# A change to a kernel

A Trainium2 kernel in raw Bass. Each change is traced through the code before it is run; then its result is given, and at the end why.

## The inputs

From the reference program:

~~~python
kernel_name = 'mk_gnn_preln_d4_gnn_r8_a6dd3f'
~~~

The reference program's inputs, by name, type and shape:

~~~text
x: float32 [6250, 64]
src: int32 [200000]
dst: int32 [200000]
edge_attr_16: float32 [200000, 16]
edge_attr_32: float32 [200000, 32]
L0_gnn_W_msg: float32 [2, 144, 128]
L0_gnn_b_msg: float32 [2, 128]
L0_gnn_W_ih: float32 [2, 192, 128]
L0_gnn_W_hh: float32 [2, 192, 64]
L0_gnn_b_ih: float32 [2, 192]
L0_gnn_b_hh: float32 [2, 192]
L1_gnn_W1: float32 [64, 128]
L1_gnn_b1: float32 [128]
L1_gnn_W2: float32 [128, 64]
L1_gnn_b2: float32 [64]
L2_gnn_W_l: float32 [64, 64]
L2_gnn_b_l: float32 [64]
L2_gnn_W_r: float32 [64, 64]
L2_gnn_W_e: float32 [16, 64]
L2_gnn_b_e: float32 [64]
L3_gnn_W1: float32 [64, 160]
L3_gnn_b1: float32 [64]
L3_gnn_W2: float32 [64, 64]
L3_gnn_b2: float32 [64]
L3_gnn_w_ih: float32 [192, 64]
L3_gnn_w_hh: float32 [192, 64]
L3_gnn_b_ih: float32 [192]
L3_gnn_b_hh: float32 [192]
~~~

## The kernel

This version passes the check below. Parts that the changes do not touch are left out, as marked.

~~~python
import concourse.bass as bass
from concourse import mybir
from contextlib import ExitStack
P = 128
N = 6250
E = 200000
H = 64
F16, F32 = 16, 32
NT = -(-N // P)
TB = 4
NB = -(-NT // TB)
NTP = NB * TB
CH = -(-E // P)
CHE = CH + 12
CHP = 13 * P
PAD_DST = 8191
GC = 6
TH = 3
GMAX = (CH + GC) * 171 >> 10
NG = -(-CH // GC)
# ... lines 21 to 23 left out
PAD_C = NG * GC
NV = NG - 1 + NT
VW = 320
VB = VW // 4 - 1
GL = NG + 3
FAR = 4096.0
SC = 6
SMAX = -(-(CH + 1) // (2 * SC))
RAW = 2 * 2 * SC
RBG = 4
RBLK = RBG * RAW
RBMAX = -(-SMAX // RBG)
EPS = 1e-5
DW = 8
WT = P // DW
NW = NT * WT
WL = 16
# ... lines 41 to 47 stand in the diff
NTQ = (NT + 3) // 4
CHB = CH + 5
DENSE = 4
ONES_F = 0x42600000
SHIFTED_F = 0x42000000
GWMAX = -(-(CH + GW) // GW)
TC = NT * P
E16W = F16 + 1
HX = H + 2 + E16W
SCALE = 8.0
BIG_BITS = 0x40404040
f32 = mybir.dt.float32
bf16 = mybir.dt.bfloat16
f16 = mybir.dt.float16
f8 = mybir.dt.float8e4
i32 = mybir.dt.int32
# ... lines 64 to 68 left out
ds = bass.ds
def gnn(nc, D, out):
    with ExitStack() as ctx:
        def sb(name, shape, dt=f32):
            return ctx.enter_context(nc.sbuf_tensor(name, shape, dt))
# ... lines 74 to 87 left out
        amat = [a.bitcast(f8).rearrange("p (s d) -> p s d", d=P) for a in amat_w]
# ... lines 89 to 93 left out
        ored = hsp_odd[:, 0:TC // 4].bitcast(i32)
# ... lines 95 to 99 left out
        x_flat = x[:, :, :].rearrange("p t f -> p (t f)")
        h = sb("h", [P, NTP, H])
        aux = h
        h_flat = h[:, :, :].rearrange("p t f -> p (t f)")
        deg = sb("deg", [P, NTP])
        mu = sb("mu", [P, NTP])
        rstd = sb("rstd", [P, NTP])
        dinv = sb("dinv", [P, NTP])
        rcnt = sb("rcnt", [P, NTP])
        has = sb("has", [P, NTP])
        src_i = sb("src_i", [P, CHP], i32)
        dst_s = sb("dst_s", [P, CHP], i16)
# ... lines 112 to 119 stand in the diff
        neg_base = sb("neg_base", [P, NTP])
        pcol_i = sb("pcol_i", [P, 1], i32)
        pcol = sb("pcol", [P, 1])
        tbase = sb("tbase", [P, NTP])
        ident = sb("ident", [P, P])
        ident_h = sb("ident_h", [P, P], bf16)
        ones_c = sb("ones_c", [P, 1])
        zrow_h = sb("zrow_h", [1, WC], bf16)
        zeros = sb("zeros", [P, RBLK])
        pwf = sb("pwf", [P, 2])
        pw = sb("pw", [P, 2], bf16)
        pw_i = sb("pw_i", [P, 4], i32)
        W = {k: sb("sb_" + k, list(a.shape)) for k, a in D.items() if k[0] == "w"}
        scr = sb("scr", [P, 3 * CHP])
        hsp = [a.bitcast(bf16).rearrange("p (t f) -> p t f", f=3 * H) for a in (scr[:, 0:NT * 3 * H // 2], hsp_odd)]
        raw = scr[:, 0:2 * CHP]
        cidx_i = scr[:, 0:CHP].bitcast(i32)
        cidx = scr[:, 2 * CHP:3 * CHP]
# ... lines 138 to 142 left out
        stat_w = sb("stat_w", [P, VW * 5 + GL])
        eparts = stat_w[:, 0:6 * SC * E16W].rearrange("p (b k j f) -> p b k j f", b=2, k=3, j=SC)
        eparts_h = stat_w[:, 0:6 * SC * E16W].bitcast(bf16).rearrange(
            "p (b k j f w) -> p b k j f w", b=2, k=3, j=SC, w=2)[:, :, :, :, :, 1]
        otile = stat_w[:, 6 * SC * E16W:6 * SC * E16W + P * SC].bitcast(bf16).rearrange("p (b d j) -> p b d j", b=2, j=SC)
        visit_tab = stat_w[0:1, 0:VW * 5].bitcast(i32).rearrange("o (b a w) -> o b a w", a=5, w=4)
        group_tab = stat_w[0:1, VW * 5:VW * 5 + GL].bitcast(i32)
        ge_visit = stat_w[:, 0:VW // 2].bitcast(bf16)
        ge_here = stat_w[:, VW // 2:VW].bitcast(bf16)
        vcol = sb("vcol", [P, 4])
        vcol_h = sb("vcol_h", [P, 2], bf16)
        itiles = sb("itiles", [P, P, SC], i16)
        rowp = scr[0:1, 0:2 * P].rearrange("o (p a) -> o p a", a=2)
        rowf = scr[0:1, 2 * P:6 * P].rearrange("o (a p) -> o a p", p=P)
        rowg = scr[0:1, 10 * P:14 * P + 8].rearrange("o (a p) -> o a p", p=P + 2)[:, :, 0:P + 1]
        rowi = scr[0:1, 6 * P:10 * P].bitcast(i32).rearrange("o (a p) -> o a p", p=P)
        cand = sb("cand", [P, TB, H])
        dif = sb("dif", [P, TB, H])
        cand_flat = cand[:, :, :].rearrange("p t f -> p (t f)")
        dif_flat = dif[:, :, :].rearrange("p t f -> p (t f)")
        bp = [2 * (TC // 4)]
        def build_part(width):
            bp[0] += width
            assert bp[0] <= CHE * E16W
            return arena[:, bp[0] - width:bp[0]]
        src_words = build_part(CHB * NTQ).bitcast(i32).rearrange("p (c k) -> p c k", k=NTQ)
# ... lines 169 to 183 stand in the diff
        dsub_f = lokey
        dsel = dst_word[:, :, 0].bitcast(i32)
        bound_words = [a[:, k * (NW // 2):(k + 1) * (NW // 2)] for a, n in ((scr, 8), (stat_w, 4), (late, 4)) for k in range(n)]
        bounds = [a.bitcast(bf16) for a in bound_words]
        edges = x_flat[:, NT * RBLK // 2:NT * RBLK // 2 + NW // 2].bitcast(f16)
        first_row = late[0:1, 0:NW]
        end_row = late[0:1, NW:2 * NW]
        rkey_i = cand_flat[:, 0:RBLK].bitcast(i32)
        rkey = cand_flat[:, RBLK:2 * RBLK]
        rsel = dif_flat[:, 0:RBLK]
        rexp = dif_flat[:, RBLK:2 * RBLK]
# ... lines 195 to 200 left out
        cidx0 = sb("cidx0", [P, RBMAX])
        last_i = sb("last_i", [P, NTP], i32)
        lp = [0]
        def late_part(width):
            lp[0] += width
            assert lp[0] <= 2 * CHP
            return late[:, lp[0] - width:lp[0]]
# ... lines 208 to 211 left out
        low_b = late_part(CHP // 2).bitcast(bf16)
        low_i = late[:, CHP // 2:CHP // 2 + CHP].bitcast(i32)
        row_g = late[0:1, CHP // 2 + CHP:CHP // 2 + CHP + VW]
        edge_used = [0]
        def edge_part(width):
            edge_used[0] += width
            assert edge_used[0] <= 3 * CHP
            return scr[:, edge_used[0] - width:edge_used[0]]
# ... lines 220 to 239 left out
        idx_st = sb("idx_st", [P, GC], i32)
# ... lines 241 to 243 left out
        hT_odd = late[0:HX, 0:TB * P]
# ... lines 245 to 260 left out
        bank_w = [ps_z[0], ps_z[1], ps_t, ps_a]
# ... lines 262 to 265 left out
        low_dram = nc.dram_tensor("low_dram", (CHP * P,), bf16).ap()
# ... lines 267 to 277 left out
        s_wsem = sem("s_wsem")
        s_keys = sem("s_keys")
        s_woh = [sem(f"s_woh{i}") for i in range(GS)]
        s_win = sem("s_win")
        s_winf = [sem(f"s_winf{i}") for i in range(GF)]
# ... lines 283 to 369 left out
        def bc(ap2, n):
            return ap2.unsqueeze(2).broadcast_to([ap2.shape[0], ap2.shape[1], n])
        def first_chunk(eng, lo, g, size=GC, last=CH + GC - 1):
            return nc.s_assert_within(eng.snap(lo + g * size), 0, last, skip_runtime_bounds_check_because=
                                      "the last group starts at or below this chunk")
        def visits(eng, block, first, last):
            lim = [(1, NG), (0, PAD_C), (0, NT - 1), (0, NT - 1), (0, PAD_C)]
# ... lines 377 to 379 left out
            vals = [nc.s_assert_within(r, *lim[first + k // 4], skip_runtime_bounds_check_because="the counts bound it")
# ... lines 381 to 386 left out
                for m, regs in enumerate(visits(eng, i, first, last)):
                    visit(None, m, *regs)
            for n0 in (NV // 4 * 4 - 4, NV // 4 * 4):
                for m, regs in enumerate(visits(eng, n0 // 4, first, last)):
                    if n0 + m < NV:
                        visit(n0 + m, m, *regs)
        def load_windows(eng, t, first):
            _, vals = nc.values_load_multi_w_load_instructions(
                win_tab[0:1, ds(t, 1), first:2, :].rearrange("o t a w -> o (t a w)"), engines=[eng.engine],
                min_val=0, max_val=CH, skip_runtime_bounds_check_because="chunk numbers and counts")
            lim = [(0, CH - 1), (0, GWMAX - 1)][first:]
            vals = [nc.s_assert_within(r, *lim[k // WT], skip_runtime_bounds_check_because="the search bounds it")
# ... lines 399 to 405 stand in the diff
                min_val=0, max_val=NT * GMAX, skip_runtime_bounds_check_because="chunk numbers and counts")
            return [nc.s_assert_within(vals[k - k0], *lim[k], skip_runtime_bounds_check_because="the search bounds it")
                    for k in which]
        consts = [k for k in D if k[0] == "w"]
        n_load = len(consts)
        dst_cm = arena[:, 0:13 * P].bitcast(i32)
        consts = [k for k in D if k[0] == "w"]
        n_load = len(consts)
        SPLIT = [(0, 13), (13, 26), (26, 39), (39, NT)]
        PT_B = 8
        PT_SPLIT = [(0, PT_B * TB), (PT_B * TB, NT)]
        block = ctx.enter_context(nc.Block())
        @block.sync
        def _(sp):
# ... lines 420 to 483 left out
            def group(g, r, landed):
                if isinstance(g, int) and not AHEAD <= g < NG - RING + AHEAD:
                    pass
                else:
                    done = sp.value_load(group_tab[0:1, ds(g - AHEAD, 1)], min_val=1, max_val=NV)
                    sp.wait_ge(s_done, done)
                    sp.sem_inc(s_free, 1)
                sp.wait_ge(s_row[r], landed)
                sp.sem_inc(s_land, 1)
            for g in range(RING):
                group(g, g, 16 * GC)
            with sp.Fori(1, NG // RING) as i:
                landed = sp.snap((i + 1) * (16 * GC))
                for r in range(RING):
                    group(i * RING + r, r, landed)
            for g in range(NG // RING * RING, NG):
                group(g, g % RING, 16 * GC * (g // RING + 1))
# ... lines 501 to 505 left out
        def _(pool):
            pool.memset(vcol_h[:, 0:1], 1.0)
            pool.iota(pcol_i[:, :], [[0, 1]], base=0, channel_multiplier=1)
            pool.iota(cidx_i, [[1, CHP]], base=1, channel_multiplier=0)
            pool.iota(rkey_i.rearrange("p (k o) -> p k o", o=2), [[P, RBLK // 2], [0, 2]], base=1,
                      channel_multiplier=0).then_inc(s_cst, 1)
            for s in (s_gtf, s_rzf, *s_rawf, *s_ohf, *s_stf, s_accf, s_df, *s_gf, *s_seg, *s_woh, *s_winf, *s_atf, *s_alf, s_qf):
# ... lines 513 to 525 left out
            pool.memset(zrow_h[:, :], 0.0)
# ... lines 527 to 533 left out
            with pool.Fori(0, NT) as t:
                lo, _, _, ng = load_range(pool, t, (0, 1, 2, 3))
                with pool.Fori(0, ng) as g:
                    c = first_chunk(pool, lo, g, 2 * SC, CH - 1)
                    for b in range(2):
                        features = e16a[:, ds(c + b * SC, SC), :]
# ... lines 540 to 553 left out
            def spread():
                pool.wait_ge(s_twd, 1)
                pool.sem_inc(s_twd, -1)
                with pool.Fori(0, NT) as t:
                    lo, ng = load_range(pool, t)
                    with pool.Fori(0, ng) as g:
                        c = first_chunk(pool, lo, g)
# ... lines 561 to 612 left out
        def _(act):
# ... lines 614 to 670 left out
            with act.Fori(0, NT) as t:
                lo, _, _, ng, nr, n0 = load_range(act, t, (0, 1, 2, 3, 4, 5))
                def columns(g, to, at):
                    c = first_chunk(act, lo, g, 2 * SC, CH - 1)
                    for b in range(2):
                        act.wait_ge(s_e1f, 1)
                        act.sem_inc(s_e1f, -1)
                        act.copy(eparts[:, b, 0, :, :], e16a[:, ds(c + b * SC, SC), :]).then_inc(s_e1, 1)
# ... lines 679 to 685 left out
                with act.If(act.snap(nr - 1)):
                    act.wait_ge(s_rawz, 1)
                    act.sem_inc(s_rawz, -1)
                    with act.Fori(RBG, ng) as g:
                        columns(g, raw, g * RAW)
                    act.drain().then_inc(s_rawc, 1)
            act.drain().then_inc(s_raw0, 1)
            for k in range(3):
                act.wait_ge(s_wc, 1)
                act.sem_inc(s_wc, -1)
                act.copy(W[f"w_i{k}"][:, :], bank_c[k][:, 256:256 + 3 * H])
                act.copy(W[f"w_h{k}"][:, :], bank_c[k][0:HX, 0:256]).then_inc(s_wcd, 1)
            act.wait_ge(s_sq, 1)
# ... lines 699 to 725 stand in the diff
                act.wait_ge(s_tp, 1)
                act.sem_inc(s_tp, -1)
                act.copy(auxT[:, b * TB * P:(b + 1) * TB * P], (ps_m, ps_acc)[b % 2][0:H, :]).then_inc(s_hT, 1)
            norm()
            split(hsp[0], h, split_rest, SCALE)
            act.wait_ge(s_low, 1)
            act.sem_inc(s_low, -1)
            act.dma_start(low_dram.rearrange("(p k) -> p k", p=P), low_b).then_inc(s_lowd, 16)
            act.wait_ge(s_lowd, 16)
            gru()
            def product(op):
                act.wait_ge(s_a, 1)
                act.sem_inc(s_a, -1)
                op().then_inc(s_aT, 1)
# ... lines 740 to 757 left out
            with act.Fori(0, NB):
                copy_uT()
                product(lambda: act.activation(aT[:, :], ps_a[:, :], ACT.Relu, bias=W["w_b1c"][:, 0:1]))
# ... lines 761 to 767 left out
            def mean_block(after):
                copy_uT()
                product(lambda: act.copy(aT[0:H, :], ps_a[0:H, :]))
# ... lines 771 to 791 left out
        def _(pe):
            def zero_acc(stop):
                return pe.matmul(ps_acc[:, 0:3 * H], zrow_h[0:1, 0:P], zrow_h[0:1, 0:3 * H], start=not stop, stop=stop)
            def spread(k):
                total = pe.value_load(tile_tab[0:1, NT:NT + 1, 2], min_val=0, max_val=NT * GMAX)
                first = pe.snap(total * k * big)
                with pe.Fori(0, NT) as t:
                    (ng,) = load_range(pe, t, (1,))
                    before = pe.value_load(tile_tab[0:1, ds(t, 1), 2:3].rearrange("o w a -> o (w a)"), min_val=0, max_val=NT * GMAX)
# ... lines 801 to 803 left out
                    def add(g):
                        landed = pe.snap((first + before + g + 1) * 16)
                        for b in range(TH):
# ... lines 807 to 812 left out
                            pe.drain().then_inc(s_gf[b], 1)
# ... lines 814 to 910 left out
            def layer(k, first=None, second=None, hh=None, pq=False):
                def turn():
                    front(True, hh is not None)
                def product(b):
                    pe.wait_ge(s_uT, 1)
                    pe.sem_inc(s_uT, -1)
                    first(b).then_inc(s_a, 1)
# ... lines 918 to 931 left out
                def block(b, late, tiles=(None, None, None)):
# ... lines 933 to 939 left out
                    else:
                        product(b)
                    if late:
# ... lines 943 to 945 left out
                    if late:
# ... lines 947 to 962 left out
                    with pe.Fori(2 if pq else 1, NB - 1) as b:
                        block(b - 1, pq, (0, 1, 2))
                        tile(k, 3)
                    tile(k, 0)
                    block(NB - 2, pq)
                    block(NB - 1, pq)
                if pq:
                    late_rows()
                    late_products()
            def build_tile(t, dense=False):
                if True:
# ... lines 974 to 993 stand in the diff
                for a in range(2):
                    for half in range(2):
                        m = pe.matmul(bank_w[2 * a + half][0:1, 0:NW // 2], vcol_h[:, 0:1],
                                      bounds[k % 8 * 2 + a][:, half * (NW // 2):(half + 1) * (NW // 2)],
                                      start=k == 0, stop=k == 12)
                m.then_inc(s_bndf, 1)
            pe.wait_ge(s_cst2, 1)
            pe.sem_inc(s_cst2, -1)
            pe.wait_ge(s_tab, 1)
            pe.sem_inc(s_tab, -1)
            pe.wait_ge(s_vt, 1)
# ... lines 1005 to 1009 left out
            def stats_tile(t, i):
                (ng,) = load_range(pe, t, (3,))
# ... lines 1012 to 1014 left out
                pe.matmul(sums, zrow_h[0:1, 0:P], zrow_h[0:1, 0:3 * E16W], start=True, stop=False)
                with pe.Fori(0, ng):
                    for b in range(2):
# ... lines 1018 to 1021 left out
                        for j in range(SC):
# ... lines 1023 to 1028 left out
                        for j in range(SC):
                            m = pe.matmul(sums, otile[:, b, :, j], eparts_h[:, b, :, j, :], start=False, stop=False)
                        m.then_inc(s_ohf[b], 1)
                pe.matmul(sums, zrow_h[0:1, 0:P], zrow_h[0:1, 0:3 * E16W], start=False, stop=True).then_inc(s_st, 1)
# ... lines 1033 to 1046 left out
            with pe.Fori(0, DENSE) as t:
                build_tile(t, True)
            with pe.Fori(DENSE, NT) as t:
# ... lines 1050 to 1064 left out
            pe.matmul(ps_d[0:1, 0, 0:VW], vcol_h[:, 0:1], ge_visit, start=True, stop=True)
            pe.matmul(ps_d[0:1, 1, 0:VW], vcol_h[:, 1:2], ge_visit, start=True, stop=True)
# ... lines 1067 to 1097 left out
        def _(v):
            def link(ins):
                ins.then_inc(s_v, 1)
                v.wait_ge(s_v, 1)
                v.sem_inc(s_v, -1)
            def block_of(buf, b):
                return buf[:, ds(b * TB, TB), :]
            def norm():
                link(v.reduce_sum(mu[:, :], x[:, :, :], AX))
                link(v.tensor_scalar(mu[:, :], mu[:, :], 1.0 / H, None, ALU.mult))
                v.tensor_tensor(pair[:, :, H:], x[:, :, :], bc(mu[:, :], H), ALU.subtract).then_inc(s_sq, 1)
# ... lines 1109 to 1111 left out
                link(v.tensor_scalar(rstd[:, :], rstd[:, :], 1.0 / H, EPS, ALU.mult, ALU.add))
# ... lines 1113 to 1118 left out
                link(v.scalar_tensor_tensor(out=h[:, :, :], in0=pair[:, :, H:], scalar=0.0,
                                            in1=bc(rstd[:, :], H), op0=ALU.max, op1=ALU.mult))
                link(v.memset(pair[:, NT:, 0:H], 0.0))
            def norm_block(b):
                xb = block_of(x, b)
                link(v.reduce_sum(mu4[:, :], xb, AX))
                link(v.tensor_scalar(mu4[:, :], mu4[:, :], 1.0 / H, None, ALU.mult))
                link(v.tensor_tensor(cand[:, :, :], xb, bc(mu4[:, :], H), ALU.subtract))
                link(v.tensor_tensor(dif[:, :, :], cand[:, :, :], cand[:, :, :], ALU.mult))
                link(v.reduce_sum(rstd4[:, :], dif[:, :, :], AX))
                link(v.tensor_scalar(rstd4[:, :], rstd4[:, :], 1.0 / H, EPS, ALU.mult, ALU.add))
# ... lines 1130 to 1132 left out
                link(v.scalar_tensor_tensor(out=block_of(h, b), in0=cand[:, :, :], scalar=0.0,
                                            in1=bc(rstd4[:, :], H), op0=ALU.max, op1=ALU.mult))
            def make_onehots(c, b):
                v.wait_ge(s_seg[b], 1)
                v.sem_inc(s_seg[b], -1)
                v.tensor_tensor(onehot[:, 2 * b:2 * b + 2, :], bc(dst_s[:, ds(c + 2 * b, 2)], P),
                                itile[:, :].unsqueeze(1).broadcast_to([P, 2, P]), ALU.is_equal).then_inc(s_oh, 1)
# ... lines 1140 to 1145 left out
            def spread():
                with v.Fori(0, NT) as t:
                    lo, ng = load_range(v, t)
                    link(v.tensor_scalar(itile[:, :], iota_h[:, 0:P], tbase[:, ds(t, 1)], None, ALU.add))
                    with v.Fori(0, ng) as g:
                        c = first_chunk(v, lo, g)
# ... lines 1152 to 1154 left out
                link(v.tensor_scalar(pair[:, 0:NT, 0:H], pair[:, 0:NT, 0:H], 1.0 / SCALE, None, ALU.mult))
            def edge_net():
                def mask(m, n2):
                    return v.tensor_tensor(masks[:, m, :, :], drel[:, n2, :].unsqueeze(1).broadcast_to([P, P, GC]),
                                           itiles[:, :, :], ALU.is_equal)
                def relative(c, t, n2):
                    return v.tensor_scalar(drel[:, n2, :], dst_s[:, ds(c, GC)], tbase[:, ds(t, 1)], None, ALU.subtract)
                def turned(m):
# ... lines 1163 to 1166 left out
                    v.tensor_scalar(onehotT[:, m, :], dst_rows[:, m, :], pcol[:, 0:1], None, ALU.is_equal).then_inc(s_ohT, 1)
# ... lines 1168 to 1175 left out
                def visit(n, m, g1, c2, t2, before):
                    def has(k):
                        return n is None or 0 <= n + k < NV
                    q = nc.s_assert_within(v.snap((g1 + (RING - 1)) % RING), 0, RING - 1,
                                           skip_runtime_bounds_check_because="the remainder of a group's number")
# ... lines 1181 to 1214 left out
                    if has(-2):
                        total(before, m).then_inc(s_v, 1)
# ... lines 1217 to 1227 left out
                for k in (NV - 2, NV - 1):
                    before = visits(v, (k + 2) // 4, 0, 4)[(k + 2) % 4][3]
                    link(summed(k))
                    link(total(before, k))
# ... lines 1232 to 1234 left out
            def to_split(b):
                v.wait_ge(s_qf, 1)
                v.sem_inc(s_qf, -1)
                v.tensor_scalar(qblk, block_of(h, b), SCALE, None, ALU.mult).then_inc(s_hb, 1)
            def candidates(g=ps_g):
                v.wait_ge(s_rz, 1)
                v.sem_inc(s_rz, -1)
                link(v.tensor_tensor(cand[:, :, :], rz[:, :, 0:H], g[:, :, 3 * H:], ALU.mult))
                v.tensor_tensor(cand[:, :, :], cand[:, :, :], g[:, :, 0:H], ALU.add).then_inc(s_cd, 1)
            def mixed(b):
# ... lines 1245 to 1247 left out
                link(v.tensor_tensor(dif[:, :, :], dif[:, :, :], rz[:, :, H:], ALU.mult))
# ... lines 1249 to 1280 left out
            def layer(staged, update, early=None, phases=True, pq=None):
# ... lines 1282 to 1294 left out
                def step(b, late):
# ... lines 1296 to 1298 left out
                    if late:
# ... lines 1300 to 1355 left out
            def split(parts, rows, rest, scale=1.0):
                v.sem_inc(s_sp1, 1)
                for t0, t1 in SPLIT:
                    v.wait_ge(s_sp2, 1)
                    v.sem_inc(s_sp2, -1)
                    v.scalar_tensor_tensor(out=rest[:, t0:t1, :], in0=rows[:, t0:t1, :], scalar=scale,
                                           in1=parts[:, t0:t1, 0:H], op0=ALU.mult, op1=ALU.subtract).then_inc(s_sp1, 1)
# ... lines 1363 to 1370 left out
            def visit_table():
                v.wait_ge(s_rows, 1)
                v.sem_inc(s_rows, -1)
                tiles, back = ps_d[0:1, 0, 0:VW], ps_d[0:1, 1, 0:VW]
# ... lines 1375 to 1378 left out
                link(v.tensor_tensor(row_g, iota_h[0:1, 0:VW], back, ALU.subtract))
                v.tensor_scalar(field(0), at(row_g, 0), 1.0, float(NG), ALU.add, ALU.min)
                v.tensor_scalar(field(1), at(row_g, 2), float(GC), float(PAD_C), ALU.mult, ALU.min)
                v.tensor_scalar(field(4), at(row_g, 4), float(GC), float(PAD_C), ALU.mult, ALU.min)
# ... lines 1383 to 1385 left out
                v.tensor_scalar(visit_tab[:, 0, 3, 0:1], row_g[:, 1:2], float(GC), None, ALU.mult)
                link(v.scalar_tensor_tensor(out=group_tab, in0=iota_h[0:1, 0:GL], scalar=1.0, in1=ps_m[0:1, 0:GL],
# ... lines 1388 to 1394 left out
            def first_sums():
# ... lines 1396 to 1398 left out
                def tile(t, b):
                    v.wait_ge(s_d, 1)
                    v.sem_inc(s_d, -1)
                    link(v.tensor_tensor(ored, ored, amat[b].rearrange("p s d -> p (s d)").bitcast(i32),
                                         ALU.bitwise_or))
                    v.sem_inc(s_alf[b], 1)
                    link(v.tensor_reduce(pair[:, ds(t, 1), 0:H],
                                         ps_z[b % 2][:, 0:3 * H].rearrange("p (k f) -> p f k", k=3), AX, ALU.add))
                    v.sem_inc(s_df, 1)
                with v.Fori(0, NT // 4) as i:
                    for b in range(4):
                        tile(i * 4 + b, b)
                tile(NT - 1, 0)
            def build_tile(t, b, dense=False):
                v.wait_ge(s_keys, 1)
                v.sem_inc(s_keys, -1)
                for i, rest, k, lo, more in load_windows(v, t, 0):
# ... lines 1416 to 1424 stand in the diff
                    group(lo, i)
                    with v.If(more):
                        with v.Fori(0, more) as g:
                            if dense:
                                for a in range(2):
                                    group(first_chunk(v, lo + (GW + a * GW), g, 2 * GW, CHB - GW), GF + a)
                            else:
                                group(first_chunk(v, lo + GW, g, GW, CHB - GW), rest)
            v.wait_ge(s_cst, 1)
            link(v.tensor_copy(cidx, cidx_i))
            v.tensor_scalar(edges, cidx[:, 0:NW], float(DW), float(-DW), ALU.mult, ALU.add)
# ... lines 1436 to 1439 left out
            link(v.tensor_scalar(mm13[:, 0, :], mm13[:, 0, :], float(1 - DW), None, ALU.add))
# ... lines 1441 to 1445 left out
            v.tensor_scalar(iota_h[:, :], cidx[:, 0:WC], -1.0, None, ALU.add)
            v.tensor_scalar(tbase[:, :], cidx[:, 0:NTP], float(P), float(-P), ALU.mult, ALU.add)
            v.tensor_scalar(neg_base[:, :], cidx[:, 0:NTP], float(-WT * P), float(WT * P), ALU.mult, ALU.add)
            v.tensor_scalar(cidx0[:, :], cidx[:, 0:RBMAX], float(P * 2 * SC * RBG), float(-P * 2 * SC * RBG),
                            ALU.mult, ALU.add)
            v.tensor_copy(pcol[:, :], pcol_i[:, :])
            v.tensor_copy(rkey, rkey_i)
            link(v.tensor_copy(itiles[:, :, :], bc(cidx[:, 0:P], SC)))
            v.tensor_scalar(itiles[:, :, :], itiles[:, :, :], float(-(P + 1)), None, ALU.add)
            v.tensor_scalar(cidx, cidx, float(P), float(-P), ALU.mult, ALU.add)
# ... lines 1456 to 1458 left out
            link(v.tensor_scalar(lohi[:, 5:6], pcol[:, :], float(P // 2 - 1), None, ALU.add))
            link(v.tensor_copy(pw_i[:, 3:4], lohi[:, 5:6]))
            link(v.tensor_scalar(pw_i[:, 1:2], pw_i[:, 3:4], 23, None, ALU.logical_shift_left))
            link(v.tensor_tensor(pwf[:, 1:2], pw_i[:, 1:2].bitcast(f32), lohi[:, 4:5], ALU.mult))
# ... lines 1463 to 1467 left out
            for half in range(2):
                cols = slice(half * (NW // 2), (half + 1) * (NW // 2))
                v.tensor_scalar(first_row[:, cols], bank_w[half][0:1, 0:NW // 2], float(CH - 1), None, ALU.min)
                v.tensor_copy(end_row[:, cols], bank_w[2 + half][0:1, 0:NW // 2])
            link(v.memset(rowp[:, :, :], 0.0))
            v.tensor_copy(rowp[:, 0:NT, 0], first_row.rearrange("o (t w) -> o t w", w=WT)[:, :, 0])
            link(v.tensor_copy(rowp[:, 0:NT, 1], end_row.rearrange("o (t w) -> o t w", w=WT)[:, :, WT - 1]))
            link(v.tensor_tensor(rowf[:, 2, :], rowp[:, :, 1], rowp[:, :, 0], ALU.subtract))
            link(v.tensor_scalar(rowf[:, 2, :], rowf[:, 2, :], 1.0, None, ALU.max))
            link(v.tensor_scalar(rowf[:, 3, :], rowf[:, 2, :], float(2 * SC - 1), None, ALU.add))
            link(v.tensor_scalar(rowf[:, 3, :], rowf[:, 3, :], float(-(-(1 << 16) // (2 * SC))), None, ALU.mult))
            link(v.tensor_copy(rowi[:, 2, :], rowf[:, 3, :]))
            link(v.tensor_scalar(rowi[:, 0, :], rowi[:, 2, :], 16, None, ALU.arith_shift_right))
            link(v.tensor_copy(rowf[:, 0, :], rowi[:, 0, :]))
            link(v.tensor_scalar(rowf[:, 2, :], rowf[:, 2, :], float(GC - 1), None, ALU.add))
            link(v.tensor_scalar(rowf[:, 2, :], rowf[:, 2, :], 171.0, None, ALU.mult))
            link(v.tensor_copy(rowi[:, 2, :], rowf[:, 2, :]))
            link(v.tensor_scalar(rowi[:, 1, :], rowi[:, 2, :], 10, None, ALU.arith_shift_right))
            link(v.tensor_copy(rowf[:, 2, :], rowi[:, 1, :]))
            link(v.tensor_scalar(rowf[:, 3, :], rowf[:, 0, :], float(RBG - 1), None, ALU.add))
            link(v.tensor_copy(rowi[:, 2, :], rowf[:, 3, :]))
            link(v.tensor_scalar(rowi[:, 3, :], rowi[:, 2, :], 2, None, ALU.arith_shift_right))
            link(v.memset(rowf[:, 1, :], 0.0))
            link(v.tensor_tensor_scan(rowf[:, 3, :], rowf[:, 2, :], rowf[:, 1, :], 0.0, ALU.add, ALU.add))
            link(v.memset(tile_tab[:, :, :], 0))
            v.memset(last_f[:, :], 0.0)
            v.tensor_scalar(tile_tab[:, 0:NT, 5], rowf[:, 0, 0:NT], float(RBG), None, ALU.min)
            v.tensor_copy(tile_tab[:, 0:NT, 3], rowi[:, 0, 0:NT])
            v.tensor_copy(tile_tab[:, 0:NT, 0], rowp[:, 0:NT, 0])
# ... lines 1497 to 1502 stand in the diff
            def sixths(to, of):
                link(v.tensor_scalar(rowf[:, 2, :], of, float(-(-(1 << 14) // GC)), None, ALU.mult))
                link(v.tensor_copy(rowi[:, 2, :], rowf[:, 2, :]))
                link(v.tensor_scalar(rowi[:, 3, :], rowi[:, 2, :], 14, None, ALU.arith_shift_right))
                link(v.tensor_copy(to, rowi[:, 3, :]))
            here, last, ahead = rowg[:, 1, 0:P], rowg[:, 3, 1:], rowg[:, 3, 0:P]
            sixths(here, rowp[:, :, 0])
            link(v.tensor_scalar(rowf[:, 3, :], rowp[:, :, 1], 1.0, -1.0, ALU.max, ALU.add))
            v.memset(rowg[:, 3, 0:1], -1.0)
            v.memset(rowf[:, 1, :], 1.0)
            sixths(last, rowf[:, 3, :])
            link(v.tensor_tensor(last, last, here, ALU.max))
            v.tensor_tensor(rowg[:, 2, 0:P], ahead, here, ALU.subtract)
            link(v.tensor_tensor(rowf[:, 2, :], last, here, ALU.subtract))
            link(v.tensor_tensor_scan(rowf[:, 3, :], rowf[:, 2, :], rowf[:, 1, :], 0.0, ALU.add, ALU.add))
            link(v.scalar_tensor_tensor(out=rowg[:, 0, 0:P], in0=rowf[:, 3, :], scalar=-1.0, in1=rowf[:, 2, :],
                                        op0=ALU.add, op1=ALU.subtract))
            link(v.tensor_scalar(rowg[:, 2, 0:NT], rowg[:, 2, 0:NT], 1.0, None, ALU.add))
            v.memset(rowg[:, 2, NT:P], 0.0)
            link(v.memset(rowg[:, 0, NT:P], FAR))
# ... lines 1523 to 1529 stand in the diff
                v.sem_inc(s_st, -1)
                v.tensor_reduce(aux[:, ds(t, 1), 0:E16W], ps_d[:, i, 0:3 * E16W].rearrange("p (k f) -> p f k", k=3),
                                AX, ALU.add).then_inc(s_stf[i], 1)
                v.tensor_copy(base[:, ds(t, 1)], cidx[:, ds(lo, 1)])
                with v.If(v.snap(nr - 1)):
                    v.wait_ge(s_rawc, 1)
                    v.sem_inc(s_rawc, -1)
                    link(v.memset(rmax[:, 0:1], 0.0))
                    with v.Fori(1, nr) as r:
                        link(v.tensor_scalar(rkey_i, raw[:, ds(r * RBLK, RBLK)].bitcast(i32), 23, None,
                                             ALU.logical_shift_right))
# ... lines 1541 to 1543 left out
                        link(v.scalar_tensor_tensor(out=rsel, in0=rexp, scalar=1.0,
                                                    in1=rsel, op0=ALU.is_ge, op1=ALU.mult))
                        link(v.reduce_max(rmax[:, 1:2], rsel, AX))
                        link(v.tensor_tensor(rmax[:, 0:1], rmax[:, 0:1], rmax[:, 1:2], ALU.max))
                    link(v.tensor_scalar(last_f[:, ds(t, 1)], rmax[:, 0:1], cidx[:, ds(lo, 1)], None, ALU.add))
            def stats_tile(t, before_it):
                lo, _, _, ng, nr = load_range(v, t, (0, 1, 2, 3, 4))
                link(v.tensor_scalar(itiles[:, :, :], itiles[:, :, :], float(P), None, ALU.add))
                def group(g):
                    c = first_chunk(v, lo, g, 2 * SC, CH - 1)
                    for b in range(2):
                        v.wait_ge(s_ohf[b], 1)
                        v.sem_inc(s_ohf[b], -1)
                        v.sem_inc(s_e3f, 1)
                        v.sem_inc(s_e1f, 1)
                        v.tensor_tensor(otile[:, b, :, :], dst_s[:, ds(c + b * SC, SC)].unsqueeze(1).broadcast_to([P, P, SC]),
                                        itiles[:, :, :], ALU.is_equal).then_inc(s_oh, 1)
                group(0)
# ... lines 1562 to 1566 left out
                with v.If(v.snap(ng - 1)):
                    with v.Fori(1, ng) as g:
                        group(g)
# ... lines 1570 to 1579 left out
            v.tensor_scalar(itiles[:, :, :], itiles[:, :, :], float(-P * (NT - 1)), None, ALU.add)
            link(v.tensor_copy(vcol[:, 0:3], ps_acc[:, 0:3]))
            v.tensor_copy(vcol_h[:, 1:2], vcol[:, 2:3])
            v.tensor_scalar(ge_visit, iota_h[:, 0:VW], vcol[:, 0:1], None, ALU.is_ge)
            v.tensor_scalar(ge_here, iota_h[:, 0:VW], vcol[:, 1:2], None, ALU.is_ge).then_inc(s_ge, 1)
            link(v.tensor_copy(rall[0], raw0.rearrange("p (t k) -> p t k", k=RBLK)))
            link(v.tensor_scalar(rall[1].bitcast(i32), rall[0].bitcast(i32), 23, None, ALU.logical_shift_right))
            link(v.tensor_copy(rall[0], rall[1].bitcast(i32)))
            link(v.tensor_tensor(rall[1], rall[0], rkey.unsqueeze(1).broadcast_to([P, NT, RBLK]), ALU.add))
            link(v.scalar_tensor_tensor(out=rall[1], in0=rall[0], scalar=1.0, in1=rall[1], op0=ALU.is_ge, op1=ALU.mult))
# ... lines 1590 to 1592 left out
            link(v.tensor_scalar(last_f[:, :], last_f[:, :], float(-(P // 2)), None, ALU.add))
            link(v.tensor_copy(deg[:, :], aux[:, :, F16]))
# ... lines 1595 to 1602 left out
            link(v.tensor_tensor(last_f[:, :], last_f[:, :], has[:, :], ALU.mult))
            link(v.tensor_scalar(last_f[:, :], last_f[:, :], 0.0, float(E - 1), ALU.max, ALU.min))
            link(v.tensor_copy(last_i[:, :], last_f[:, :]))
            v.sem_inc(s_last, 1)
            v.tensor_scalar(dsub, dst_i, 3, 26, ALU.bitwise_and, ALU.logical_shift_left)
            link(v.tensor_scalar(dsel, dst_i[:, 0:CHB], 2, 1, ALU.logical_shift_right, ALU.bitwise_and))
            link(v.tensor_scalar(dsub, dsub, ONES_F, None, ALU.bitwise_or))
            link(v.tensor_tensor(dst_word[:, :, 1], dsub_f[:, 0:CHB], dsel, ALU.mult))
            v.tensor_scalar(srch, src_i[:, :], P - 1, None, ALU.bitwise_and)
            link(v.tensor_tensor(dst_word[:, :, 0], dsub_f[:, 0:CHB], dst_word[:, :, 1], ALU.subtract))
            link(v.tensor_scalar(dsub, dst_i, 3, None, ALU.logical_shift_right))
            link(v.tensor_scalar(lokey, dsub, float(P), None, ALU.mult))
            link(v.tensor_tensor(lokey, lokey, srch, ALU.add))
            link(v.tensor_scalar(src_byte.bitcast(i32), src_i[:, 0:CHB], 7, 3, ALU.logical_shift_right, ALU.bitwise_and))
            v.tensor_scalar(srch, src_i[:, :], 9, None, ALU.logical_shift_right)
            link(v.tensor_scalar(src_byte.bitcast(i32), src_byte.bitcast(i32), 26, None, ALU.logical_shift_left))
# ... lines 1619 to 1633 stand in the diff
                build_tile(i * 2 + 1, 1, True)
            with v.Fori(DENSE // 2, NT // 2) as i:
                build_tile(i * 2, 0)
                build_tile(i * 2 + 1, 1)
            build_tile(NT - 1, 0)
            v.wait_ge(s_lgd, 1)
            v.sem_inc(s_lgd, -1)
            link(v.tensor_tensor(aux[:, 0:NT, 32:32 + F16], last_rows, bc(has[:, 0:NT], F16), ALU.mult))
            link(v.tensor_copy(aux[:, :, 48:49], has[:, :].unsqueeze(2)))
            v.memset(aux[:, :, 49:50], 1.0).then_inc(s_stg, 1)
            v.wait_ge(s_x, 16)
            norm()
# ... lines 1646 to 1659 left out
            link(v.tensor_tensor(pair[:, :, H:], h[:, :, :], bc(deg[:, :], H), ALU.mult))
            gru(0)
            def gru_staged(b):
                link(v.tensor_tensor(stage[:, :, H:], block_of(h, b), bc(deg[:, ds(b * TB, TB)], H), ALU.mult))
                put_rows(b)
            def gru_update(b):
# ... lines 1666 to 1668 left out
                link(v.tensor_tensor(block_of(h, b), block_of(h, b), bc(dinv[:, ds(b * TB, TB)], H), ALU.mult))
                to_split(b)
            layer(gru_staged, gru_update, early=candidates)
            def conv_sum(b):
                link(v.tensor_tensor(stage[:, :, 0:H], stage[:, :, 0:H], block_of(h, b), ALU.add))
                return v.tensor_tensor(stage[:, :, 0:H], stage[:, :, 0:H], bc(dinv[:, ds(b * TB, TB)], H), ALU.mult)
            def conv_staged(b):
                conv_sum(b).then_inc(s_stg, 1)
            def scaled(b):
                v.wait_ge(s_gt, 1)
                v.sem_inc(s_gt, -1)
                link(v.tensor_tensor(block_of(h, b), ps_g[:, :, 0:H], bc(dinv[:, ds(b * TB, TB)], H), ALU.mult))
# ... lines 1681 to 1683 left out
            def conv_out(b):
                link(conv_sum(b))
                link(v.tensor_tensor(block_of(x, b), block_of(x, b), stage[:, :, 0:H], ALU.add))
                link(v.tensor_tensor(block_of(x, b), block_of(x, b),
                                     W["w_b2r"][:, :].unsqueeze(1).broadcast_to([P, TB, H]), ALU.add))
# ... lines 1689 to 1691 left out
            def mean_staged(b):
                link(v.tensor_copy(stage[:, :, H:], block_of(h, b)))
                v.tensor_tensor(stage[:, :, 0:H], stage[:, :, 0:H], bc(rcnt[:, ds(b * TB, TB)], H),
                                ALU.mult).then_inc(s_stg, 1)
# ... lines 1696 to 1715 left out
def kernel(**inputs):
# ... lines 1717 to 1719 left out
    I = {k: np.asarray(a) for k, a in inputs.items()}
    def edges(a, pad):
        full = np.full((CHP * P,) + a.shape[1:], pad, a.dtype)
# ... lines 1723 to 1733 left out
    e16p[:, :, :F16] = edges(I["edge_attr_16"], 0).reshape(CHP, P, F16)[:CHE]
    A = {
        "x_nm": xp.reshape(NTP, P, H).transpose(1, 0, 2).reshape(P, NTP * H),
        "srcT": src.reshape(CHP, P).T, "dstT": dst.reshape(CHP, P).T, "dst_lin": dst,
        "e16": I["edge_attr_16"],
        "e16p": e16p.transpose(1, 0, 2).reshape(P, CHE * E16W),
        "e32g": edges(I["edge_attr_32"], 0).reshape(CHP, P, F32)[:PAD_C + GC].reshape(
# ... lines 1741 to 1755 left out
    A["w_b2r"] = np.broadcast_to(I["L1_gnn_b2"], (P, H))
# ... lines 1757 to 1773 left out
~~~

## The check

Each version is built for the chip and then run in the instruction-level simulator with its race detector on. The run must end, and the outputs must be finite and agree with the reference within bounds. A version can fail by a data race, a semaphore race, a deadlock, NaN or inf, wrong values, a read of memory that it has not written, or a refusal by the build. The simulator fills memory that was never written with NaN and refuses most reads of bytes that still belong to an earlier tile. The race detector takes semaphore waits and drains, with what follows from them, as order. Queue order serves between TensorE's matmuls and transposes, except in the row-tile case below; on another engine it does not order a compute instruction's write after an earlier compute instruction's read, whatever the distance. It also counts as data races, when nothing orders them, two engines on one PSUM bank and 32-partition quadrant, reads included; two matmuls from different row tiles of one tiling mode into one bank and quadrant; and two Pool instructions in which different Q7 cores both read or both write the same 16 partitions, the cores being counted from each operand's start partition. A wait on an engine's compute instruction covers its earlier compute instructions. Most reads of SBUF or PSUM bytes last written under another tensor's name are refused, padding included.

## Change 1, to the kernel above

~~~diff
--- before.py
+++ after.py
@@ -41,7 +41,7 @@
 WK = 7
 WP = NW // WK
 WC = NT * DW
-GW = 2
+GW = 3
 GF = 4
 GS = GF + 2
 WARM = 16
@@ -112,8 +112,8 @@
         late = sb("late", [P, 2 * CHP])
         lokey = x_flat[:, CHP:2 * CHP]
         dst_i = late[:, CHP:2 * CHP].bitcast(i32)
-        key_pairs = late[:, :].bitcast(f16).rearrange("p (c j) -> p c j", j=GW)
-        tile_tab = sb("tile_tab", [1, NT + 1, 7], i32)
+        keys = late[:, :].bitcast(f16).rearrange("p (c a) -> p c a", a=2)
+        tile_tab = sb("tile_tab", [1, NT + 1, 8], i32)
         win_tab = x_flat[0:1, 0:2 * NW].bitcast(i32).rearrange("o (t a w) -> o t a w", a=2, w=WT)
         flag = sb("flag", [1, 4], i32)
         iota_h = sb("iota_h", [P, WC], f16)
@@ -169,15 +169,16 @@
         src_hot = src_words.rearrange("p c k -> p (c k)").bitcast(u8).rearrange("p (c s) -> p c s", s=4 * NTQ)[:, :, 0:NT]
         src_byte = late[:, CHP:CHP + CHB]
         dst_word = build_part(CHB * 2).rearrange("p (c k) -> p c k", k=2)
-        hi_words = stat_w[:, VW:VW + GS * GW * WC // 4]
-        oh_hi_i = hi_words.bitcast(i32).rearrange("p (u j s k) -> p u j s k", u=GS, j=GW, k=2)
-        oh_hi = hi_words.bitcast(f8).rearrange("p (u j c) -> p u j c", u=GS, j=GW)
-        lo_end = NT * F16 + 2 * NW + WT * P * GW // 2
-        lo_words = [cand_flat[:, 0:P], cand_flat[:, P:2 * P], dif_flat[:, 0:P], dif_flat[:, P:2 * P],
-                    scr[:, lo_end:lo_end + P], scr[:, lo_end + P:lo_end + 2 * P]]
-        oh_lo = [a.bitcast(bf16).rearrange("p (s j) -> p s j", j=GW) for a in lo_words]
-        iota_w = scr[:, NT * F16 + 2 * NW:NT * F16 + 2 * NW + WT * P * GW // 2].bitcast(f16).rearrange(
-            "p (w s j) -> p w s j", w=WT, j=GW)
+        iota_at = NT * F16 + 2 * NW
+        lo_at = iota_at + WT * P // 2
+        hi_at = lo_at + GS * GW * P // 2
+        HI = GW * WC // 4
+        iota_w = scr[:, iota_at:lo_at].bitcast(f16).rearrange("p (w s a) -> p w s a", w=WT, a=2)
+        oh_lo = [scr[:, lo_at + u * GW * P // 2:lo_at + (u + 1) * GW * P // 2].bitcast(bf16).rearrange(
+            "p (j s) -> p j s", j=GW) for u in range(GS)]
+        hi_words = [stat_w[:, VW + u * HI:VW + (u + 1) * HI] for u in range(GS - 1)] + [scr[:, hi_at:hi_at + HI]]
+        oh_hi_i = [a.bitcast(i32).rearrange("p (j s k) -> p j s k", j=GW, k=2) for a in hi_words]
+        oh_hi = [a.bitcast(f8).rearrange("p (j c) -> p j c", j=GW) for a in hi_words]
         last_rows = scr[:, 0:NT * F16].rearrange("p (t f) -> p t f", f=F16)
         srch = x_flat[:, 0:CHP].bitcast(i32)
         dsub = lokey.bitcast(i32)
@@ -399,7 +400,7 @@
                     for k, r in enumerate(vals)]
             return [(k % GF, GF + k % 2, k, *vals[k::WT]) for k in range(WT)]
         def load_range(eng, t, which=(0, 1)):
-            lim = [(0, CH - 1), (1, GMAX), (0, NT * GMAX), (1, SMAX), (1, RBMAX), (1, RBG), (0, CH - 1)]
+            lim = [(0, CH - 1), (1, GMAX), (0, NT * GMAX), (1, SMAX), (1, RBMAX), (1, RBG), (0, CH - 1), (1, RBMAX)]
             k0, k1 = which[0], which[-1] + 1
             _, vals = nc.values_load_multi_w_load_instructions(
                 tile_tab[0:1, ds(t, 1), k0:k1].rearrange("o w a -> o (w a)"), engines=[eng.engine],
@@ -699,27 +700,35 @@
             act.sem_inc(s_sq, -1)
             act.activation(dinv[:, :], dinv[:, :], ACT.Sqrt).then_inc(s_sqd, 1)
             act.preload_act_table(ACT.Copy)
-            def tile_keys(t, b):
-                act.activation(key_pairs[:, b * CHP:(b + 1) * CHP, 0], lokey, ACT.Identity, bias=neg_base[:, ds(t, 1)])
-                act.activation(key_pairs[:, b * CHP:(b + 1) * CHP - 1, 1], lokey[:, 1:], ACT.Identity,
-                               bias=neg_base[:, ds(t, 1)]).then_inc(s_keys, 1)
+            def all_keys(t, b):
+                return act.activation(keys[:, b * CHP:(b + 1) * CHP, :], bc(lokey, 2), ACT.Identity,
+                                      bias=neg_base[:, t:t + 1])
+            def tile_keys(before, b):
+                lo, n = load_range(act, before, (6, 7))
+                with act.Fori(0, n) as g:
+                    c = first_chunk(act, lo, g, RBG * 2 * SC, CH - 1)
+                    act.activation(keys[:, ds(c + b * CHP, RBG * 2 * SC), :], bc(lokey[:, ds(c, RBG * 2 * SC)], 2),
+                                   ACT.Identity, bias=neg_base[:, ds(before + 1, 1)])
+                act.drain().then_inc(s_keys, 1)
             def build_tile(b):
                 act.wait_ge(s_atf[b], 1)
                 act.sem_inc(s_atf[b], -1)
                 for w in range(WT):
                     act.wait_ge(s_win, 1)
                     act.sem_inc(s_win, -1)
+                    act.sem_inc(s_woh[w % GF], 1)
                     act.activation(amat[b][:, :, w * DW:(w + 1) * DW],
                                    bank_w[w % GF][:, 0:WC].rearrange("p (s d) -> p s d", d=DW), ACT.Copy,
                                    scale=1.0 / SCALE, saturate=False).then_inc(s_winf[w % GF], 1)
                 act.drain().then_inc(s_at[b], 1)
             act.wait_ge(s_build, 1)
             act.sem_inc(s_build, -1)
-            tile_keys(0, 0)
+            all_keys(0, 0).then_inc(s_keys, 1)
+            all_keys(1, 1)
             with act.Fori(0, NT // 2) as i:
-                tile_keys(i * 2 + 1, 1)
+                tile_keys(i * 2, 1)
                 build_tile(0)
-                tile_keys(i * 2 + 2, 0)
+                tile_keys(i * 2 + 1, 0)
                 build_tile(1)
             build_tile(0)
             for b in range(NB):
@@ -974,20 +983,23 @@
                     for i, rest, _, more in load_windows(pe, t, 1):
                         pe.wait_ge(s_winf[i], 1)
                         pe.sem_inc(s_winf[i], -1)
-                        def group(u):
-                            pe.wait_ge(s_wsem, 1)
-                            pe.sem_inc(s_wsem, -1)
-                            for j in range(GW):
-                                m = pe.matmul(bank_w[i][:, 0:WC], oh_lo[u][:, :, j], oh_hi[:, u, j, :],
-                                              start=u < GF and j == 0, stop=False)
-                            m.then_inc(s_woh[u], 1)
-                        group(i)
+                        def product(u, j, **flags):
+                            return pe.matmul(bank_w[i][:, 0:WC], oh_lo[u][:, j, :], oh_hi[u][:, j, :],
+                                             **{"start": False, "stop": False, **flags})
+                        pe.wait_ge(s_wsem, 1)
+                        pe.sem_inc(s_wsem, -1)
+                        product(i, 0, start=True)
+                        for j in range(1, GW - 1):
+                            product(i, j)
                         with pe.If(more):
                             with pe.Fori(0, more):
                                 for u in (GF, GF + 1) if dense else (rest,):
-                                    group(u)
-                        pe.matmul(bank_w[i][:, 0:1], zrow_h[0:1, 0:P], zrow_h[:, 0:1], start=False,
-                                  stop=True).then_inc(s_win, 1)
+                                    pe.wait_ge(s_wsem, 1)
+                                    pe.sem_inc(s_wsem, -1)
+                                    for j in range(GW):
+                                        m = product(u, j)
+                                    m.then_inc(s_woh[u], 1)
+                        product(i, GW - 1, stop=True).then_inc(s_win, 1)
             pe.wait_ge(s_cst, 1)
             for k in range(13):
                 pe.wait_ge(s_bnd, k + 1)
@@ -1416,9 +1428,11 @@
                     def group(c, u):
                         v.wait_ge(s_woh[u], 1)
                         v.sem_inc(s_woh[u], -1)
-                        v.tensor_tensor(oh_lo[u], iota_w[:, k, :, :],
-                                        key_pairs[:, ds(c + b * CHP, 1), :].broadcast_to([P, P, GW]), ALU.is_equal)
-                        v.tensor_tensor(oh_hi_i[:, u, :, :, :],
+                        v.tensor_tensor(oh_lo[u].rearrange("p j (s a) -> p j s a", a=2),
+                                        iota_w[:, k, :, :].unsqueeze(1).broadcast_to([P, GW, P // 2, 2]),
+                                        keys[:, ds(c + b * CHP, GW), :].unsqueeze(2).broadcast_to([P, GW, P // 2, 2]),
+                                        ALU.is_equal)
+                        v.tensor_tensor(oh_hi_i[u],
                                         src_hot[:, ds(c, GW), :].unsqueeze(3).broadcast_to([P, GW, NT, 2]),
                                         dst_word[:, ds(c, GW), :].unsqueeze(2).broadcast_to([P, GW, NT, 2]),
                                         ALU.mult).then_inc(s_wsem, 1)
@@ -1497,6 +1511,7 @@
             v.tensor_copy(tile_tab[:, 0:NT, 1], rowi[:, 1, 0:NT])
             v.tensor_copy(tile_tab[:, 1:NT + 1, 2], rowf[:, 3, 0:NT])
             v.tensor_copy(tile_tab[:, 0:NT - 1, 6], rowp[:, 1:NT, 0])
+            v.tensor_copy(tile_tab[:, 0:NT - 1, 7], rowi[:, 3, 1:NT])
             link(v.tensor_copy(tile_tab[:, 0:NT, 4], rowi[:, 3, 0:NT]))
             v.wait_ge(s_zero, 1)
             v.sem_inc(s_tab, 3)
@@ -1523,7 +1538,9 @@
             v.sem_inc(s_vt, 1)
             link(v.tensor_tensor(end_row, end_row, first_row, ALU.subtract))
             link(v.tensor_scalar(end_row, end_row, 1.0, -1.0, ALU.max, ALU.add))
-            link(v.tensor_scalar(end_row[:, 0:DENSE * WT], end_row[:, 0:DENSE * WT], 2.0, None, ALU.add))
+            link(v.tensor_scalar(end_row[:, 0:DENSE * WT], end_row[:, 0:DENSE * WT], 3.0, float(-(-(1 << 14) // 6)),
+                                 ALU.add, ALU.mult))
+            link(v.tensor_scalar(end_row[:, DENSE * WT:], end_row[:, DENSE * WT:], float(-(-(1 << 14) // 3)), None, ALU.mult))
             def stats_end(t, i):
                 lo, _, _, _, nr = load_range(v, t, (0, 1, 2, 3, 4))
                 v.wait_ge(s_st, 1)
@@ -1619,15 +1636,14 @@
             link(v.tensor_scalar(src_byte.bitcast(i32), src_byte.bitcast(i32), SHIFTED_F, None, ALU.bitwise_or))
             link(v.tensor_scalar(src_byte, src_byte, 1.0 / 32, None, ALU.mult))
             for w in range(WT):
-                v.tensor_scalar(iota_w[:, w, :, :], bc(iota_h[:, 0:P], GW), float(w * P), None, ALU.add)
+                v.tensor_scalar(iota_w[:, w, :, :].rearrange("p s a -> p (s a)"), iota_h[:, 0:P], float(w * P), None, ALU.add)
             for k in range(NTQ):
                 last = v.scalar_tensor_tensor(out=src_words[:, :, k], in0=srch[:, 0:CHB], scalar=float(k), in1=src_byte,
                                               op0=ALU.is_equal, op1=ALU.mult)
             link(last)
             v.tensor_copy(win_tab[:, :, 0, :], first_row.rearrange("o (t w) -> o t w", w=WT))
             link(v.tensor_copy(win_tab[:, :, 1, :], end_row.rearrange("o (t w) -> o t w", w=WT)))
-            v.tensor_scalar(win_tab[:, 0:DENSE, 1, :], win_tab[:, 0:DENSE, 1, :], 2, None, ALU.arith_shift_right)
-            link(v.tensor_scalar(win_tab[:, DENSE:, 1, :], win_tab[:, DENSE:, 1, :], 1, None, ALU.arith_shift_right))
+            link(v.tensor_scalar(win_tab[:, :, 1, :], win_tab[:, :, 1, :], 14, None, ALU.arith_shift_right))
             v.sem_inc(s_build, 2)
             with v.Fori(0, DENSE // 2) as i:
                 build_tile(i * 2, 0, True)
~~~

### Trace

1. The diff in order.
- GW goes 2 to 3, which moves GWMAX.
- `late` is viewed as `keys`, each chunk's key stored twice. `tile_tab` gets 8 columns.
- `iota_w`, `oh_lo` and one `oh_hi` slot lie in `scr`; five `oh_hi` slots lie in `stat_w`.
- `load_range` gets a limit for column 7.
- ScalarE: `all_keys` fills both halves once, `tile_keys` refreshes part of a half, and `build_tile` now increments `s_woh[w % GF]`.
- TensorE: the static slot's last matmul closes the window. The dummy `zrow_h` matmul goes, and so does the static slot's `s_woh` increment.
- VectorE: new operand shapes, column 7, and the scaling of `end_row` and `win_tab`.

2. Sizes. NT=49, CH=1563, CHP=1664, WC=392, CHB=1568, GWMAX=522. In `scr` (4992 words): iota_at = 784+1568 = 2352, lo_at = 3376, hi_at = 3376+6·3·64 = 4528, HI = 294, end 4822. All slots are disjoint and fit. `iota_w` has 1024 words = 2048 f16 = 16·64·2. `oh_lo` has 192 words = 384 bf16 = 3·128. `oh_hi` has 294 words = 1176 fp8 = 3·392, and as i32 it is 3·49·2.

3. Does the `stat_w` growth damage a live table? Slots 0 to 4 cover 320 to 1790. `ge_visit` and `ge_here` end at 320. `group_tab` starts at 1600 and is now overlapped. It is written in `visit_table`, together with `visit_tab` (0 to 1600) and with `row_g` in `late`. Those two were already overlapped by the old hi slots and by the keys, so the table has to be made after the build, and `group_tab` with it. The call itself is left out; the printed overlaps fix its place.

4. Does `scr` from 3376 to 4822 hold live `cidx` (3328 to 4992)? The printed users of `cidx` are the constants and `stats_end`, before `s_build`. The old `iota_w` overwrote 2352 to 4400 of the same tensor. Linked VectorE operations stand between those reads and the first slot write. No printed reader of the new tail follows.

5. Operands. The lo comparison is [P,3,64,2] on all three sides: `iota_w` repeated over j, `keys` repeated over s. Element 2s+a holds iota 2s+a plus w·128 against the key of chunk c+j. That is three free dimensions, all in SBUF from partition 0. The matmul takes lhsT bf16 [128,128] and fp8 [128,392] into one bank, 392 ≤ 512 columns. The `a=2` copy is only a layout; both values are the same.

6. Group counts. `end_row` becomes n-1. Dense: (n+2)·2731 >> 14 = floor((n+2)/6) = ceil((n-3)/6). Others: (n-1)·5462 >> 14 = ceil((n-3)/3). n=1 gives 0 and 0; n=4 gives 1 and 1; n=9 gives 1 and 2. The largest product, about 1565·5462 = 8.5 million, is below 2^24, and the rounding excess stays below one step. `more` is at most 520 against the limit 521.

7. Chunk bounds. The last dense second group starts at most at 1562+3 = 1565, which is CHB-GW; it reads up to 1567, inside CHB. Static groups start at most at 1562.

8. Partial keys: is every chunk that is read right? For tile t=before+1, column 6 is its first chunk and column 7 is rowi[3] of t, that is ceil(ceil(count/12)/4) blocks. `RBG * 2 * SC` = 48, so at least count chunks are refreshed. The final c is below lo+count, at most 1562, and c+48 ≤ 1610 < 1664. Half 0 writes stay below half 1. Column 7 is copied for tiles 1 to 48 before the link; `rowi[:, 3]` is not rewritten until `sixths`. The largest `before` is 47, so the zero in row 48 is not loaded.

9. Could a group reach past the refreshed chunks and match a stale key? Those chunks hold destinations of tiles above t, or padding. The stale base belongs to a tile at or below t (0 or 1 at first), so the key is at least 2048 and no iota value of 0 to 2047 equals it. Fp16 rounding keeps it at 2048 or above, or makes it inf. A chunk shared by tiles t-1 and t is column 6's own chunk and is refreshed. An empty window's group finds no match either.

10. Keys order. `all_keys(0,0)` signals tile 0. `all_keys(1,1)` and `tile_keys(0,1)` precede a drain whose increment covers both for VectorE. Their overlapping write-after-write is on ScalarE alone, whose queue the Trainium skill's PSUM page calls strict FIFO. `s_keys` gets 1+48 increments for 49 waits. Overwriting half 0 with tile 2 follows `build_tile(0)`, which consumed 16 `s_win`; each follows the TensorE waits on `s_wsem`, which follow VectorE's reads. Half 1 is guarded the same way by `build_tile(1)`.

11. Static slot release. Trip w=0: VectorE takes `s_woh[0]`, fills and increments `s_wsem`. TensorE runs products 0 and 1, the `more` groups in slots 4 and 5, then product 2 with `s_win`. ScalarE waits on `s_win` and increments `s_woh[0]`; at w=4 VectorE may refill. The Trainium skill's TensorE page states that matmuls complete in program order, so that wait covers the reads of products 0 and 1 also. At w=12 to 15 the credits return for the next tile's w=0 to 3. Each semaphore holds at most one credit, so initial and later increments do not meet one wait.

12. Does ScalarE's forwarding close a cycle? ScalarE waits on `s_atf[b]` before it returns credits. The printed VectorE build code gives nothing that this wait needs. TensorE was already held by `s_winf[i]`, which ScalarE gives. VectorE can lead by four windows, enough for TensorE to reach each `s_win`. The `s_wsem` counts are 1 plus `more`, or 1 plus 2·`more` when dense, on both sides.

13. PSUM. `start=True` is on product(i,0) and all later writes of that bank cover the same 392 columns. ScalarE reads after the product with `stop=True`, and the next start waits on `s_winf[i]`. Four banks rotate, so no reader shares a bank with a writer. The removed dummy matmul carried only the stop and the `s_win` increment, both moved.

14. Forecast. The riskiest new accesses are the stale key chunks and slot i's refill. The first is closed by bases never above the current tile, the second by `act.wait_ge(s_win, 1)` ahead of the `s_woh` increment. What remains open is left-out uses of `scr` and `stat_w`. A pass is expected.

Verdict before the run: it passes the check (chance of passing: 81 in 100).

### Result

The version failed with a data race.

~~~text
RaceCondition: Single-core race (core 0)
WRITE(late) without proper synchronization with prior op WRITE(late) which is Activation instruction #629, but this WRITE is only synchronized with Activation instructions through #627.
Prior Instruction I-7139 : ACT Activation out=[dt.float16@late_set+3328:[[6656, 128], [1, 3328]]] in=[dt.float32@x_set+1664:[[3328, 128], [1, 1664], [0, 2]], dt.float32@neg_base_set+1:[[52, 128], [1, 1]], 1, 0] func=ActivationFunctionType.Identity 
Current Instruction I-7187 : ACT Activation out=[dt.float16@late_set:R[Activation_tmp_7185][[6656, 128], [1, 96]]] in=[dt.float32@x_set:R[Activation_tmp_7173][[3328, 128], [1, 48], [0, 2]], dt.float32@neg_base_set:R[Activation_tmp_7179][[52, 128], [1, 1]], 1, 0] func=ActivationFunctionType.Identity 
~~~

## Why change 1 failed

Another version passed the same check. Against the failing version:

~~~diff
--- before.py
+++ after.py
@@ -725,6 +725,7 @@
             act.sem_inc(s_build, -1)
             all_keys(0, 0).then_inc(s_keys, 1)
             all_keys(1, 1)
+            act.drain()
             with act.Fori(0, NT // 2) as i:
                 tile_keys(i * 2, 1)
                 build_tile(0)
~~~

`all_keys(1,1)` writes all of the second half of `keys`: the message's prior write starts at f16 element 3328 = 2·1664 and takes its bias from `neg_base_set+1`. The next call on ScalarE, `tile_keys(i * 2, 1)` with i=0, rewrites 48 chunks of that half per trip, 96 f16 elements, as in I-7187. Nothing but queue order stands between the two. The drain in `tile_keys` comes after its activations, and the increment of `all_keys(0, 0)` is earlier and waited on by VectorE. That the register address of I-7187 means this first trip is likely; later trips have drains in between.

The deciding rule is the check's: waits and drains, with what follows from them, count as order, and between compute instructions of one engine queue order serves only between TensorE's matmuls and transposes, except in the row-tile case. The message applies it to a write after a write on ScalarE.

The added `act.drain()` after `all_keys(1, 1)` supplies the missing order properly.

A chip would not be harmed by this pair. Both activations read the same `lokey` and use the bias of tile 1 (`t:t+1` with t=1, `ds(before + 1, 1)` with before=0), so the overlapping bytes are equal in either order. No chip run shows it.

In the earlier kernel the two activations of `tile_keys` wrote different lanes, successive calls wrote different halves, and a `build_tile` with its drain lay before each half's reuse.

The trace in hindsight. Step 10 went wrong. It found the exact pair and closed it with "Their overlapping write-after-write is on ScalarE alone, whose queue the Trainium skill's PSUM page calls strict FIFO." Strict FIFO describes the queue; that page does not say that one ScalarE write has landed before the next begins, and between compute instructions of one engine the check grants queue order only to TensorE's matmuls and transposes, except in the row-tile case. The check's sentence about a write after a read on other engines does not exempt two writes.

The printed code showed it: `all_keys(1, 1)` carries no increment, and the first activation in `tile_keys` comes before that function's `act.drain()`. The step noted this drain, but it serves VectorE's read, not the overwrite.

The same step missed that both writes use the bias of tile 1, which makes the bytes equal. Step 14 then named stale key chunks and slot refill as the riskiest accesses and left this pair out. The numbers in steps 2, 6, 7 and 8 recount correctly.

To carry over. When a full fill is followed by partial refreshes of the same buffer on ScalarE, look for a drain or wait between the fill and the first refresh; under this check neither the FIFO queue nor equal values replaces it.
